# A change to a kernel

A Trainium2 kernel in raw Bass. Each change is traced through the code before it is run; then its result is given, and at the end why.

## The inputs

The reference program's inputs, by name, type and shape:

~~~text
L0_attn_a_x: float32 [16, 512, 128]
L0_attn_a_w_in: float32 [384, 128]
L0_attn_a_b_in: float32 [384]
L0_attn_a_w_out: float32 [128, 128]
L0_attn_a_b_out: float32 [128]
L0_attn_b_Wqkv: float32 [384, 128]
L0_attn_b_Wo: float32 [128, 128]
L0_attn_b_log_xi: float32 [16]
L0_attn_b_pi_gate_logit: float32 [16]
L0_attn_b_e_gate_logit: float32 [16]
L0_ffn_gate_w: float32 [16, 128]
L0_ffn_Wg: float32 [16, 256, 128]
L0_ffn_Wu: float32 [16, 256, 128]
L0_ffn_Wd: float32 [16, 128, 256]
L0_ffn_Ws_g: float32 [256, 128]
L0_ffn_Ws_u: float32 [256, 128]
L0_ffn_Ws_d: float32 [128, 256]
~~~

## The kernel

This version passes the check below. Parts that the changes do not touch are left out, as marked.

~~~python
from contextlib import ExitStack
import math
import numpy as np
import concourse.bass as bass
from concourse import mybir
F32 = mybir.dt.float32
BF16 = mybir.dt.bfloat16
U32 = mybir.dt.uint32
I32 = mybir.dt.int32
ALU = mybir.AluOpType
ACT = mybir.ActivationFunctionType
AX = mybir.AxisListType
P = 128
B, N, D = 16, 512, 128
H, DH = 16, 8
T = N // P
E, FE, CAP = 16, 256, 64
FJ = FE // P
EPS = 1e-5
MASKED = -1.0e30
STRIDE_A, SEG_A = 4, 64
# ... lines 22 to 27 left out
def need(eng, sem, value):
    if isinstance(value, int) and value <= 0:
        return
    eng.wait_ge(sem, value)
def need_apart(eng, sem, value, least):
    if isinstance(value, int):
        return need(eng, sem, value)
    at = eng.to_reg(value)
    eng.wait_ge(sem, least)
    eng.wait_ge(sem, at)
class Count:
    def __init__(self, sem, per_turn):
        self.sem, self.per_turn = sem, per_turn
# ... lines 41 to 45 left out
    def wait(self, eng):
        eng.wait_ge(self.sem, self.base + self.n)
    def wait_apart(self, eng):
        need_apart(eng, self.sem, self.base + self.n, self.n)
    def end(self, what):
        assert self.n == self.per_turn, (what, self.n, self.per_turn)
def live(m, count):
    return not isinstance(m, int) or 0 <= m < count
def pipeline(eng, body, count, peel, drain):
    for n in range(peel):
        body(n, n % 2, n // 2)
    with eng.Fori(peel // 2, count // 2) as j:
        body(2 * j, 0, j)
        body(2 * j + 1, 1, j)
    for n in range(count, count + drain):
# ... lines 61 to 66 stand in the diff
    with ExitStack() as ctx:
        def sb(name, shape, dt=F32):
            return ctx.enter_context(nc.sbuf_tensor(f"{tag}_{name}", shape, dt))
        def sem(name):
            return ctx.enter_context(nc.semaphore(f"{tag}_{name}"))
        ps = ctx.enter_context(nc.psum_tensor(f"{tag}_ps", [P, 8, 512], F32))
        ident = sb("ident", [P, P])
        xr = sb("xr", [P, B * T, D])
        gw = sb("gw", [P, E])
        wsh = sb("wsh", [P, 2 * FE])
        wdsh = sb("wdsh", [P, FJ, D])
        stats = sb("stats", [P, 2, T, 6])
        mv = sb("mv", [P, 2, T, 2])
        ve = sb("ve", [P, 2, T])
# ... lines 81 to 88 stand in the diff
        pr = sb("pr", [P, 2, T, P])
        red = sb("red", [P, B * T])
        rows = sb("rows", [P, 2, N])
        top = sb("top", [P, 2, CAP])
        pos = sb("pos", [P, 2, CAP], U32)
        topd = sb("topd", [P, 2, 2, CAP])
        posd = sb("posd", [P, 2, 2, CAP])
        roff_i = sb("roff_i", [P, 1], I32)
# ... lines 97 to 114 stand in the diff
        logits_read = sem("logits_read")
# ... lines 116 to 123 stand in the diff
        probs_ready = sem("probs_ready")
        rows_turned = sem("rows_turned")
        rows_ready = sem("rows_ready")
        top_ready = sem("top_ready")
        top_turned = sem("top_turned")
        tokens_ready = sem("tokens_ready")
        gathered = [sem(f"gathered{s}") for s in range(2)]
        w_loaded = [sem(f"w_loaded{s}") for s in range(2)]
        e_turned = sem("e_turned")
        xgT_ready = sem("xgT_ready")
        e_gu = sem("e_gu")
        e_gelu = sem("e_gelu")
        e_h = sem("e_h")
        e_down = sem("e_down")
# ... lines 138 to 177 stand in the diff
            nc.gpsimd.memset(ident[:], 0.0).then_inc(pool_setup, 1)
            nc.gpsimd.memset(expo[:], -0.5).then_inc(pool_setup, 1)
            nc.gpsimd.iota(roff_i[:], [[0, 1]], base=0, channel_multiplier=1).then_inc(pool_setup, 1)
            pool.wait_ge(pool_setup, 3)
            nc.gpsimd.affine_select(out=ident[:], in_=ident[:], compare_op=ALU.not_equal, fill=1.0, base=0,
                                    pattern=[[-1, P]], channel_multiplier=1).then_inc(pool_setup, 1)
            def rstd_step(n, s, half):
                if live(n, B):
# ... lines 186 to 331 stand in the diff
                    chain.wait_apart(dve)
                    for t in range(T):
# ... lines 334 to 368 stand in the diff
                at[0] += 1
                dve.wait_ge(vchain, at[0])
            dve.wait_ge(logits_read, B)
            link(nc.vector.tensor_reduce(red[:], lg[:, :, :], AX.X, ALU.max))
            nc.vector.tensor_tensor(lg[:, :, :], lg[:, :, :], red[:].unsqueeze(2).to_broadcast([P, B * T, E]),
                                    ALU.subtract).then_inc(shifted, 1)
            dve.wait_ge(exped, 1)
            link(nc.vector.tensor_reduce(red[:], lg[:, :, :], AX.X, ALU.add))
            link(nc.vector.reciprocal(red[:], red[:]))
            for g in range(2):
                half_b = slice(g * B // 2 * T, (g + 1) * B // 2 * T)
                last = nc.vector.tensor_tensor(
                    pr[:, g, :, :].rearrange("p t (b e) -> p b t e", e=E),
                    lg[:, half_b, :].rearrange("p (b t) e -> p b t e", t=T),
                    red[:, half_b].rearrange("p (b t) -> p b t", t=T).unsqueeze(3).to_broadcast([P, B // 2, T, E]),
                    ALU.mult)
            last.then_inc(probs_ready, 1)
            dve.wait_ge(pool_setup, 4)
            link(nc.vector.tensor_scalar(roff_i[:], roff_i[:], int(math.log2(E)), int(math.log2(N)),
                                         ALU.logical_shift_right, ALU.logical_shift_left))
# ... lines 389 to 395 stand in the diff
                    last = nc.vector.max(top[:, g, at8], rows[:, g, :])
                    last.then_inc(vchain, 1)
                    at[0] += 1
                for g in range(2):
                    dve.wait_ge(vchain, at[0] - 1 + g)
                    nc.vector.max_index(pos[:, g, at8], top[:, g, at8], rows[:, g, :]).then_inc(vchain, 1)
                at[0] += 2
                if r < CAP // 8 - 1:
                    for g in range(2):
                        dve.wait_ge(vchain, at[0] - 1 + g)
                        nc.vector.match_replace(rows[:, g, :], top[:, g, at8], rows[:, g, :], -1.0)\
                            .then_inc(vchain, 1)
                    at[0] += 2
                dve.wait_ge(vchain, at[0])
            for g in range(2):
                for a in range(2):
                    nc.vector.tensor_copy(topd[:, g, a, :], top[:, g, :])
                    last = nc.vector.tensor_scalar(posd[:, g, a, :], pos[:, g, :], roff[:, g:g + 1], None, ALU.add)
            last.then_inc(top_ready, 1)
            dve.wait_ge(top_turned, 1)
            tok_v = tokens[:].rearrange("p (e k) -> p e k", k=PAIRS)
# ... lines 417 to 447 stand in the diff
        self.filled0, self.read0, self.first_slot = filled0, read0, first_slot
        self.least = least or self
        self.uses = [u for u in now if u[1]]
        self.uses_before = [u for u in before if u[1]]
        self.at = {label: k for k, (label, _) in enumerate(self.uses)}
    def slot(self, label):
        return (self.first_slot + self.at[label]) % 3
    def filled(self, label):
        return self.filled0 + self.at[label] + 1
    def read(self, label):
        k = self.at[label]
        reader = self.uses[k][1]
        return reader, self.read0[reader] + sum(r == reader for _, r in self.uses[:k + 1])
# ... lines 461 to 464 left out
    def freed(self, label):
        k = self.at[label] - 3
# ... lines 467 to 471 left out
def attention_block(nc, tag, src, dst, turns, w_qkv, w_o, causal_tiles, bias=None, gates=None, keep=None):
# ... lines 473 to 480 left out
    for half in range(2):
# ... lines 482 to 549 left out
        before = [counts(j) for j in range(-2, i)]
# ... lines 551 to 567 left out
    with ExitStack() as ctx:
        def sb(name, shape, dt=F32):
            return ctx.enter_context(nc.sbuf_tensor(f"{tag}_{name}", shape, dt))
        def sem(name):
            return ctx.enter_context(nc.semaphore(f"{tag}_{name}"))
        ps = ctx.enter_context(nc.psum_tensor(f"{tag}_ps", [P, 8, 512], F32))
        ident = sb("ident", [P, P])
# ... lines 575 to 580 left out
        xr = sb("xr", [P, turns * T, D])
        stats = sb("stats", [P, T, 6])
        mv = sb("mv", [P, T, 2])
        ve = sb("ve", [P, T])
        expo = sb("expo", [P, T])
        rstd = sb("rstd", [P, T])
        xn = sb("xn", [P, T, D])
        xnT = sb("xnT", [P, T * P])
# ... lines 589 to 608 left out
        x_loaded = sem("x_loaded")
        vchain = sem("vchain")
# ... lines 611 to 613 left out
        rstd_ready = sem("rstd_ready")
        xn_ready = sem("xn_ready")
# ... lines 616 to 627 left out
        y_stored = sem("y_stored")
# ... lines 629 to 649 left out
        def wait_read(eng, step, label):
            reader, count = step.read(label)
            eng.wait_ge(psum_read[reader], count)
        @block.sync
        def _(sp):
            def load(j):
                sp.dma_start(xr[:, bass.ds(j * T, T), :], src(j)).then_inc(x_loaded, 16)
            load(0)
            sp.dma_start(wqkv[:], w_qkv).then_inc(consts_loaded, 16)
            sp.dma_start(wo[:], w_o).then_inc(consts_loaded, 16)
# ... lines 660 to 663 left out
            else:
                sp.dma_start(brow[:], bias).then_inc(consts_loaded, 16)
            if keep:
                sp.dma_start(*keep).then_inc(kept, 16)
            sp.sem_inc(y_free, 1)
            def work(step):
                i = step.i
                for label, _ in step.now:
                    if label == "stats":
                        if not isinstance(i, int) or i > -2:
                            sp.wait_ge(x_loaded, 16 * (i + 2))
                            load(i + 2)
                    elif label == "proj":
                        wait_read(sp, step, "proj")
                        sp.dma_start(dst(i - 1), y[:, :, :]).then_inc(y_stored, 16)
                        sp.wait_ge(y_stored, 16 * i)
                        sp.sem_inc(y_free, 1)
            run(sp, work)
            if keep:
                sp.wait_ge(kept, 16)
        @block.gpsimd
        def _(pool):
            nc.gpsimd.memset(expo[:], -0.5).then_inc(pool_setup, 1)
            nc.gpsimd.memset(ident[:], 0.0).then_inc(pool_setup, 1)
# ... lines 688 to 705 left out
            nc.gpsimd.tensor_copy(identb[:], ident[:]).then_inc(pool_setup, 1)
# ... lines 707 to 723 left out
            def work(step):
                i, j, odd = step.i, step.i + 2, step.odd
                labels = [label for label, _ in step.now]
                if "aggregate" in labels:
                    pool.wait_ge(var_ready, j + 1)
                    nc.gpsimd.tensor_tensor(rstd[:], ve[:], expo[:], ALU.pow).then_inc(rstd_ready, 1)
# ... lines 730 to 755 left out
        def _(act):
# ... lines 757 to 764 left out
            def work(step):
                i, odd = step.i, step.odd
                for label, reader in step.now:
# ... lines 768 to 787 left out
                    elif label[:3] == "qkv":
# ... lines 789 to 792 left out
                        nc.scalar.activation(qkv[:, odd, 2 * c:2 * c + 2, :],
                                             here.rearrange("p (a x) -> p a x", a=2)[:, :, 0:3 * D],
                                             ACT.Copy).then_inc(psum_read["act"], 1)
                    elif label == "oT":
                        nc.scalar.activation(oT[:], here[:, 0:T * P], ACT.Copy).then_inc(psum_read["act"], 1)
                    else:
                        out, turn = {"k0": (kT, odd), "k1": (kT, 1 - odd), "r0": (qT, odd), "r1": (qT, odd)}[label]
                        c = int(label[1])
                        nc.scalar.activation(out[:, turn, 4 * c:4 * c + 4, :],
                                             here.bitcast(BF16).rearrange("p (a x) -> p a x", a=4),
                                             ACT.Copy).then_inc(psum_read["act"], 1)
            run(act, work)
        @block.tensor
        def _(pe):
# ... lines 807 to 818 left out
            def work(step):
                i, odd, least = step.i, step.odd, step.least.i
                for label, reader in step.now:
# ... lines 822 to 852 left out
                    kind, number = label.rstrip("0123456789"), int("0" + label.lstrip("abcdefghijklmnopqrstuvwxyzTN"))
                    if kind in ("k", "q", "r"):
# ... lines 855 to 861 left out
                        for pair in range(4 * number, 4 * number + 4):
                            for t in range(T):
                                at = ((pair % 4) * T + t) * P
# ... lines 865 to 895 left out
                    elif kind == "sums":
                        need_apart(pe, ot_copied, 2 * i, 2 * least)
                        for b, sets in enumerate(BANKS):
                            for t in range(T):
                                at = 512 * (t // 2) + ((t % 2) * H + 4 * sets[0]) * (DH + 1)
# ... lines 901 to 917 left out
        def _(dve):
            if whole:
                at = [0]
                def link(ins):
                    ins.then_inc(setup_chain, 1)
                    at[0] += 1
                    dve.wait_ge(setup_chain, at[0])
# ... lines 925 to 998 left out
            def work(step):
# ... lines 1000 to 1002 left out
                for label, reader in step.now:
                    if label == "stats":
                        chain.turn(j)
                        dve.wait_ge(x_loaded, 16 * (j + 1))
                        for t in range(T):
                            chain.add(nc.vector.bn_stats(stats[:, t, :], tile(t)))
                    elif label == "aggregate":
# ... lines 1010 to 1013 left out
                        nc.vector.tensor_scalar(ve[:], mv[:, :, 1], EPS, None, ALU.add).then_inc(var_ready, 1)
                    elif label == "xn":
                        dve.wait_ge(rstd_ready, j + 1)
# ... lines 1017 to 1019 left out
                        last.then_inc(xn_ready, 1)
# ... lines 1021 to 1054 left out
                    elif label == "xnT":
                        nc.vector.tensor_copy(xnT[:], here[:, 0:T * P]).then_inc(psum_read["dve"], 1)
# ... lines 1057 to 1061 left out
                    elif label == "sums":
# ... lines 1063 to 1067 left out
                        nc.vector.tensor_tensor(on[:, :, :].rearrange("p (a t) (h e) -> p a (t h) e", a=2, e=DH),
                                                sums[:, :, :, 0:DH],
                                                osum[:, :, :].unsqueeze(3).to_broadcast([P, 2, T // 2 * H, DH]),
                                                ALU.mult).then_inc(psum_read["dve"], 1)
                    elif label == "proj":
                        dve.wait_ge(y_free, i)
                        nc.vector.tensor_tensor(y[:, :, :], here[:, 0:T * D].rearrange("p (t d) -> p t d", d=D),
                                                xr[:, bass.ds((i - 1) * T, T), :], ALU.add)\
                            .then_inc(psum_read["dve"], 1)
            run(dve, work)
def kernel(**inputs):
# ... lines 1079 to 1082 left out
    def put(name, a):
        a = np.ascontiguousarray(a)
        arrays[name] = a
        return nc.dram_tensor(name, a.shape, mybir.dt.from_np(a.dtype), kind="ExternalInput").ap()
    g = {k: np.asarray(v) for k, v in inputs.items()}
    x = put("x", g["L0_attn_a_x"])
    gate = put("gate_wT", g["L0_ffn_gate_w"].T)
    f = "L0_ffn_"
    wd = g[f + "Wd"].transpose(0, 2, 1).reshape(E, FJ, P, D).transpose(0, 2, 1, 3).reshape(E, P, FJ * D)
    w_exp = put("w_exp", np.concatenate([g[f + "Wg"].transpose(0, 2, 1), g[f + "Wu"].transpose(0, 2, 1), wd], axis=2))
    w_sh = put("w_sh", np.concatenate([g[f + "Ws_g"].T, g[f + "Ws_u"].T], axis=1))
    wd_sh = put("wd_sh", g[f + "Ws_d"].T)
    f = "L0_attn_a_"
    wa = put("wa_inT", g[f + "w_in"].T)
    oa = put("wa_outT", g[f + "w_out"].T)
    bias = put("bias_a", np.concatenate([g[f + "b_in"], g[f + "b_out"]])[None, :])
    f = "L0_attn_b_"
    wb = put("wb_inT", g[f + "Wqkv"].T)
    ob = put("wb_outT", g[f + "Wo"].T)
    gates = [put(n, g[f + n]) for n in ("log_xi", "pi_gate_logit", "e_gate_logit")]
    out = nc.dram_tensor("out", (B, N, D), F32, kind="ExternalOutput").ap()
    xn = nc.dram_tensor("xn", (B, N, D), F32, kind="Internal").ap()
    x1, x2, x3 = (nc.dram_tensor(f"x{n}", (B, N, D), F32, kind="Internal").ap() for n in (1, 2, 3))
    every4, every4_out = (a.rearrange("b (p r) d -> p b r d", r=STRIDE_A) for a in (x, x1))
    others, others_out = (a.rearrange("b (p r) d -> (b p) (r d)", r=STRIDE_A)[:, D:] for a in (x, x1))
    attention_block(nc, "a", lambda i: every4[:, bass.ds(i * T, T), 0, :],
                    lambda i: every4_out[:, bass.ds(i * T, T), 0, :], B // T, wa, oa, False, bias=bias,
                    keep=(others_out, others))
    moe_block(nc, "f1", x1, x2, xn, gate, w_exp, w_sh, wd_sh)
    attention_block(nc, "b", lambda i: x2[i].rearrange("(t p) d -> p t d", p=P),
                    lambda i: x3[i].rearrange("(t p) d -> p t d", p=P), B, wb, ob, True, gates=gates)
    moe_block(nc, "f2", x3, out, xn, gate, w_exp, w_sh, wd_sh)
    r = _run(nc, [arrays], core_ids=[0])
    return r.results[0]["out"]
~~~

## The check

Each version is built for the chip and then run in the instruction-level simulator with its race detector on. The run must end, and the outputs must be finite and agree with the reference within bounds. A version can fail by a data race, a semaphore race, a deadlock, NaN or inf, wrong values, a read of memory that it has not written, or a refusal by the build. The simulator fills memory that was never written with NaN and refuses most reads of bytes that still belong to an earlier tile. The race detector takes semaphore waits and drains, with what follows from them, as order. Queue order serves between TensorE's matmuls and transposes, except in the row-tile case below; on another engine it does not order a compute instruction's write after an earlier compute instruction's read, whatever the distance. It also counts as data races, when nothing orders them, two engines on one PSUM bank and 32-partition quadrant, reads included; two matmuls from different row tiles of one tiling mode into one bank and quadrant; and two Pool instructions in which different Q7 cores both read or both write the same 16 partitions, the cores being counted from each operand's start partition. A wait on an engine's compute instruction covers its earlier compute instructions. Most reads of SBUF or PSUM bytes last written under another tensor's name are refused, padding included.

## Change 1, to the kernel above

~~~diff
--- before.py
+++ after.py
@@ -61,6 +61,8 @@
         body(n, n % 2, n // 2)
 def moe_block(nc, tag, src, dst, xn_dram, gate_w, w_exp, w_sh, wd_sh):
     UNITS = 2 * FJ
+    EARLY = 4
+    AHEAD = 12
     PAIRS = B // 2
     xn_rows = xn_dram.rearrange("b n d -> (b n) d")
     dst_rows = dst.rearrange("b n d -> (b n) d")
@@ -81,8 +83,10 @@
         expo = sb("expo", [P, T])
         rstd = sb("rstd", [P, 2, T])
         xn = sb("xn", [P, 2, T, D])
+        xn_again = sb("xn_again", [P, 2, T, D])
         xnT = sb("xnT", [P, 2, N])
         gel = sb("gel", [P, 2, 512])
+        up = sb("up", [P, 2, 512])
         hT = sb("hT", [P, 2, FJ, 2 * 512])
         y = sb("y", [P, 2, T, D])
         lg = sb("lg", [P, B * T, E])
@@ -97,18 +101,19 @@
         roff = sb("roff", [P, 2])
         tokens = sb("tokens", [P, E * PAIRS], U32)
         weight = sb("weight", [P, E, PAIRS])
-        xg = sb("xg", [P, 2, PAIRS, D])
+        xg = sb("xg", [P, E, PAIRS, D])
         xgT = sb("xgT", [P, 2, 1024])
         wexp = sb("wexp", [P, 2, 2 * FE + FJ * D])
         eo = sb("eo", [P, 2, PAIRS, D])
         consts_loaded = sem("consts_loaded")
-        x_loaded = sem("x_loaded")
+        x_loaded = [sem(f"x_loaded{s}") for s in range(2)]
         pool_setup = sem("pool_setup")
         vchain = sem("vchain")
         var_ready = sem("var_ready")
         rstd_ready = sem("rstd_ready")
         xn_ready = sem("xn_ready")
         xn_stored = [sem(f"xn_stored{s}") for s in range(2)]
+        xn_back = [sem(f"xn_back{s}") for s in range(2)]
         turned = sem("turned")
         xnT_ready = sem("xnT_ready")
         logits_done = sem("logits_done")
@@ -116,8 +121,11 @@
         gu_done = sem("gu_done")
         gelu_done = sem("gelu_done")
         h_ready = sem("h_ready")
+        h_early = sem("h_early")
         down_done = sem("down_done")
+        y_copied = sem("y_copied")
         y_ready = sem("y_ready")
+        y_early = sem("y_early")
         y_stored = [sem(f"y_stored{s}") for s in range(2)]
         shifted = sem("shifted")
         exped = sem("exped")
@@ -138,40 +146,60 @@
         eo_ready = sem("eo_ready")
         scattered = sem("scattered")
         block = ctx.enter_context(nc.Block())
+        def wait_h(eng, n, j):
+            if isinstance(n, int) and n < EARLY:
+                need(eng, h_early, FJ * n + j + 1 if n >= 0 else 0)
+            else:
+                eng.wait_ge(h_ready, FJ * (n - EARLY) + j + 1)
+        def wait_y(eng, n):
+            if isinstance(n, int) and n < EARLY:
+                need(eng, y_early, n + 1)
+            else:
+                eng.wait_ge(y_ready, n - EARLY + 1)
         @block.sync
         def _(sp):
+            def load_x(b, s):
+                sp.dma_start(xr[:, bass.ds(b * T, T), :],
+                             src[b].rearrange("(t p) d -> p t d", p=P)).then_inc(x_loaded[s], 16)
+            load_x(0, 0)
+            load_x(1, 1)
             sp.dma_start(gw[:], gate_w).then_inc(consts_loaded, 16)
             sp.dma_start(wsh[:], w_sh).then_inc(consts_loaded, 16)
             sp.dma_start(wdsh[:], wd_sh.rearrange("(j p) d -> p j d", p=P)).then_inc(consts_loaded, 16)
-            def load_x(b):
-                sp.dma_start(xr[:, bass.ds(b * T, T), :],
-                             src[b].rearrange("(t p) d -> p t d", p=P)).then_inc(x_loaded, 16)
+            def norm_step(n, s, half):
+                if live(n + 2, B):
+                    sp.wait_ge(x_loaded[s], 16 * (half + 1))
+                    load_x(n + 2, s)
+                sp.wait_ge(xn_ready, n + 1)
+                sp.dma_start(xn_dram[n].rearrange("(t p) d -> p t d", p=P), xn[:, s, :, :])\
+                    .then_inc(xn_stored[s], 16)
+            norm_step(0, 0, 0)
+            norm_step(1, 1, 0)
+            with sp.Fori(1, B // 2 - 1) as j:
+                norm_step(2 * j, 0, j)
+                norm_step(2 * j + 1, 1, j)
+            norm_step(B - 2, 0, B // 2 - 1)
+            norm_step(B - 1, 1, B // 2 - 1)
+            def expert_load(n, s, half):
+                need(sp, e_down, n - 1)
+                sp.dma_start(wexp[:, s, :], w_exp[n]).then_inc(w_loaded[s], 16)
+            for s in range(2):
+                expert_load(s, s, 0)
+                sp.wait_ge(xn_stored[s], 16 * B // 2)
             def shared_step(n, s, half):
-                if live(n + 1, B):
-                    need(sp, x_loaded, 16 * (n + 1))
-                    load_x(n + 1)
                 if live(n, B):
-                    sp.wait_ge(xn_ready, n + 1)
-                    sp.dma_start(xn_dram[n].rearrange("(t p) d -> p t d", p=P), xn[:, s, :, :])\
-                        .then_inc(xn_stored[s], 16)
-                m = n - 2
+                    need(sp, turned, B + n - 1 if not isinstance(n, int) or n >= 2 else 0)
+                    sp.dma_start(xn_again[:, s, :, :], xn_dram[n].rearrange("(t p) d -> p t d", p=P))\
+                        .then_inc(xn_back[s], 16)
+                m, ms = n - 3, 1 - s
                 if live(m, B):
-                    sp.wait_ge(y_ready, m + 1)
-                    sp.dma_start(dst[m].rearrange("(t p) d -> p t d", p=P), y[:, s, :, :])\
-                        .then_inc(y_stored[s], 16)
-            load_x(0)
-            for n in range(4):
-                shared_step(n, n % 2, n // 2)
-            with sp.Fori(2, B // 2 - 1) as j:
-                shared_step(2 * j, 0, j)
-                shared_step(2 * j + 1, 1, j)
-            for n in range(B - 2, B + 2):
-                shared_step(n, n % 2, n // 2)
-            def expert_load(n, s, half):
-                if live(n, E):
-                    need(sp, e_down, n - 1)
-                    sp.dma_start(wexp[:, s, :], w_exp[n]).then_inc(w_loaded[s], 16)
-            pipeline(sp, expert_load, E, 2, 0)
+                    wait_y(sp, m)
+                    sp.dma_start(dst[m].rearrange("(t p) d -> p t d", p=P), y[:, ms, :, :])\
+                        .then_inc(y_stored[ms], 16)
+            pipeline(sp, shared_step, B, EARLY + 4, 3)
+            with sp.Fori(1, E // 2) as j:
+                expert_load(2 * j, 0, j)
+                expert_load(2 * j + 1, 1, j)
             sp.wait_ge(scattered, 16 * PAIRS * E)
         @block.gpsimd
         def _(pool):
@@ -186,146 +214,237 @@
                     pool.wait_ge(var_ready, n + 1)
                     nc.gpsimd.tensor_tensor(rstd[:, s, :], ve[:, s, :], expo[:], ALU.pow).then_inc(rstd_ready, 1)
             pipeline(pool, rstd_step, B, 2, 0)
+            for n in range(EARLY + 1):
+                for j in range(FJ):
+                    if n < EARLY:
+                        if j == 0:
+                            need(pool, down_done, n - 1)
+                        pool.wait_ge(gelu_done, FJ * n + j + 1)
+                        nc.gpsimd.tensor_tensor(hT[:, n % 2, j, 0:512], gel[:, j, :], up[:, j, :], ALU.mult)\
+                            .then_inc(h_early, 1)
+                    if j == 0 and n > 0:
+                        pool.wait_ge(y_copied, n)
+                        y_m = y[:, (n - 1) % 2, :, :]
+                        nc.gpsimd.tensor_tensor(y_m, y_m, xr[:, (n - 1) * T:n * T, :], ALU.add).then_inc(y_early, 1)
             pool.wait_ge(tokens_ready, 1)
             for s in range(2):
                 pool.wait_ge(xn_stored[s], 16 * B // 2)
-                pool.wait_ge(y_stored[s], 16 * B // 2)
             def indices(e, k):
                 return bass.IndirectOffsetOnAxis(ap=tokens[:, e * PAIRS + k:e * PAIRS + k + 1], axis=0)
-            def gather(e):
-                need(pool, e_turned, e - 1)
-                for k in range(PAIRS):
-                    nc.gpsimd.indirect_dma_start(xg[:, e % 2, k, :], None, xn_rows, indices(e, k))\
+            def gather(e, pairs):
+                if pairs[0] == 0:
+                    need(pool, gathered[e % 2], 16 * PAIRS * (e // 2))
+                for k in pairs:
+                    nc.gpsimd.indirect_dma_start(xg[:, e, k, :], None, xn_rows, indices(e, k))\
                         .then_inc(gathered[e % 2], 16)
-            gather(0)
-            gather(1)
+            for e in range(AHEAD):
+                gather(e, range(PAIRS))
+            for s in range(2):
+                pool.wait_ge(y_stored[s], 16 * B // 2)
             for e in range(E):
-                if e + 2 < E:
-                    gather(e + 2)
                 pool.wait_ge(eo_ready, e + 1)
                 need(pool, scattered, 16 * PAIRS * e)
                 for k in range(PAIRS):
                     nc.gpsimd.indirect_dma_start(dst_rows, indices(e, k), eo[:, e % 2, k, :], None,
                                                  compute_op=ALU.add).then_inc(scattered, 16)
+                if AHEAD + e // 2 < E:
+                    gather(AHEAD + e // 2, range(e % 2 * PAIRS // 2, (e % 2 + 1) * PAIRS // 2))
         @block.scalar
         def _(act):
-            def shared_step(n, s, half):
-                if not live(n, B):
-                    return
-                act.wait_ge(turned, n + 1)
-                need(act, gu_done, FJ * (n - 1))
+            def norm_step(n, s, half):
+                if live(n, B):
+                    act.wait_ge(turned, n + 1)
+                    need(act, logits_done, n - 1)
+                    nc.scalar.activation(xnT[:, s, :], ps[:, s, :], ACT.Copy).then_inc(xnT_ready, 1)
+                m, ms = n - 1, 1 - s
+                if live(m, B):
+                    act.wait_ge(logits_done, m + 1)
+                    nc.scalar.activation(lg[:, bass.ds(m * T, T), :],
+                                         ps[:, 2 + ms, 0:T * E].rearrange("p (t e) -> p t e", e=E), ACT.Copy)\
+                        .then_inc(logits_read, 1)
+            pipeline(act, norm_step, B, 4, 1)
+            def copy_turned(n, s):
+                act.wait_ge(turned, B + n + 1)
+                if isinstance(n, int) and n < 2:
+                    act.wait_ge(logits_done, B)
+                else:
+                    act.wait_ge(gu_done, FJ * (n - 1))
                 nc.scalar.activation(xnT[:, s, :], ps[:, 0, :], ACT.Copy).then_inc(xnT_ready, 1)
+            def shared_step(n, s, half, early, last_batch=False):
                 for j in range(FJ):
                     act.wait_ge(gu_done, FJ * n + j + 1)
-                    need(act, h_ready, FJ * (n - 1) + j + 1)
-                    nc.scalar.activation(gel[:, j, :], ps[:, 2 + 2 * j, :], ACT.Gelu).then_inc(gelu_done, 1)
-            pipeline(act, shared_step, B, 4, 0)
+                    wait_h(act, n - 1, j)
+                    last = nc.scalar.activation(gel[:, j, :], ps[:, 2 + 2 * j, :], ACT.Gelu)
+                    if early:
+                        last = nc.scalar.activation(up[:, j, :], ps[:, 3 + 2 * j, :], ACT.Copy)
+                    last.then_inc(gelu_done, 1)
+                    if j == 0 and not last_batch:
+                        copy_turned(n + 1, 1 - s)
+                    if j == 0 and isinstance(n, int) and 0 < n <= EARLY:
+                        act.wait_ge(down_done, n)
+                        need(act, y_stored[1 - s], 16 * (half + s - 1))
+                        nc.scalar.activation(y[:, 1 - s, :, :], ps[:, 6, :].rearrange("p (t d) -> p t d", d=D),
+                                             ACT.Copy).then_inc(y_copied, 1)
             act.wait_ge(shifted, 1)
             nc.scalar.activation(lg[:, :, :], lg[:, :, :], ACT.Exp).then_inc(exped, 1)
-            def expert_step(n, s, half):
-                if not live(n, E):
-                    return
+            copy_turned(0, 0)
+            for n in range(EARLY + 2):
+                shared_step(n, n % 2, n // 2, n < EARLY)
+            with act.Fori(EARLY // 2 + 1, B // 2 - 1) as j:
+                shared_step(2 * j, 0, j, False)
+                shared_step(2 * j + 1, 1, j, False)
+            shared_step(B - 2, 0, B // 2 - 1, False)
+            shared_step(B - 1, 1, B // 2 - 1, False, True)
+            def copy_gathered(n, s):
                 act.wait_ge(e_turned, n + 1)
                 need(act, e_gu, UNITS * (n - 1))
                 nc.scalar.activation(xgT[:, s, :].rearrange("p (a c) -> p a c", a=2), ps[:, 0:2, :], ACT.Copy)\
                     .then_inc(xgT_ready, 1)
+            def expert_step(n, s, last_expert=False):
                 for u in range(UNITS):
                     act.wait_ge(e_gu, UNITS * n + u + 1)
-                    if u >= 2 or not isinstance(n, int) or n > 0:
+                    if isinstance(n, int) and n == 0 and u < 2:
+                        wait_h(act, B - 1, FJ - 1)
+                    else:
                         act.wait_ge(e_h, UNITS * n + u - 1)
-                    elif n == 0:
-                        act.wait_ge(h_ready, FJ * B)
                     nc.scalar.activation(gel[:, u % 2, :], ps[:, 2 + 2 * (u % 2), :], ACT.Gelu).then_inc(e_gelu, 1)
-            pipeline(act, expert_step, E, 2, 0)
+                    if u == UNITS - 2 and not last_expert:
+                        copy_gathered(n + 1, 1 - s)
+            copy_gathered(0, 0)
+            expert_step(0, 0)
+            expert_step(1, 1)
+            with act.Fori(1, E // 2 - 1) as j:
+                expert_step(2 * j, 0)
+                expert_step(2 * j + 1, 1)
+            expert_step(E - 2, 0)
+            expert_step(E - 1, 1, True)
         @block.tensor
         def _(pe):
             pe.wait_ge(pool_setup, 4)
             pe.wait_ge(consts_loaded, 48)
-            def shared_step(n, s, half):
+            def norm_step(n, s, half):
                 if live(n, B):
                     pe.wait_ge(xn_ready, n + 1)
-                    need(pe, xnT_ready, n)
+                    need(pe, xnT_ready, n - 1)
                     for t in range(T):
-                        last = nc.tensor.transpose(ps[:, 0, t * P:(t + 1) * P], xn[:, s, t, :], ident[:])
+                        last = nc.tensor.transpose(ps[:, s, t * P:(t + 1) * P], xn[:, s, t, :], ident[:])
                     last.then_inc(turned, 1)
                 m, ms = n - 1, 1 - s
                 if live(m, B):
-                    pe.wait_ge(h_ready, FJ * (m + 1))
-                    need(pe, y_ready, m - 1)
+                    pe.wait_ge(xnT_ready, m + 1)
+                    need(pe, logits_read, m - 1)
                     for t in range(T):
-                        for j in range(FJ):
-                            last = nc.tensor.matmul(ps[:, 6 + ms, t * D:(t + 1) * D],
-                                                    hT[:, ms, j, t * P:(t + 1) * P], wdsh[:, j, :],
-                                                    start=(j == 0), stop=(j == FJ - 1))
-                    last.then_inc(down_done, 1)
-                if live(n, B):
-                    pe.wait_ge(xnT_ready, n + 1)
-                    need(pe, logits_read, n)
+                        last = nc.tensor.matmul(ps[:, 2 + ms, t * E:(t + 1) * E], xnT[:, ms, t * P:(t + 1) * P],
+                                                gw[:], start=True, stop=True)
+                    last.then_inc(logits_done, 1)
+            pipeline(pe, norm_step, B, 4, 1)
+            def turn_rows():
+                pe.wait_ge(xnT_ready, B)
+                pe.wait_ge(probs_ready, 1)
+                for g in range(2):
                     for t in range(T):
-                        last = nc.tensor.matmul(ps[:, 1, t * E:(t + 1) * E], xnT[:, s, t * P:(t + 1) * P], gw[:],
-                                                start=True, stop=True)
-                    last.then_inc(logits_done, 1)
+                        last = nc.tensor.transpose(ps[:, 1 + 6 * g, t * P:(t + 1) * P], pr[:, g, t, :], ident[:])
+                last.then_inc(rows_turned, 1)
+            def turn_top():
+                pe.wait_ge(top_ready, 1)
+                for g in range(2):
+                    nc.tensor.transpose(ps[:, 1, g * P:(g + 1) * P],
+                                        topd[:, g, :, :].rearrange("p a c -> p (a c)"), ident[:])
+                    last = nc.tensor.transpose(ps[:, 1, (2 + g) * P:(3 + g) * P],
+                                               posd[:, g, :, :].rearrange("p a c -> p (a c)"), ident[:])
+                last.then_inc(top_turned, 1)
+            def turn_again(n, s, loads):
+                pe.wait_ge(xn_back[s], 16 * loads)
+                need(pe, xnT_ready, B + n)
+                for t in range(T):
+                    last = nc.tensor.transpose(ps[:, 0, t * P:(t + 1) * P], xn_again[:, s, t, :], ident[:])
+                last.then_inc(turned, 1)
+            def down(m, ms):
+                wait_h(pe, m, FJ - 1)
+                wait_y(pe, m - 1)
+                for t in range(T):
                     for j in range(FJ):
-                        need(pe, h_ready, FJ * (n - 1) + j + 1)
-                        for half_w in range(2):
-                            last = nc.tensor.matmul(ps[:, 2 + 2 * j + half_w, :],
-                                                    wsh[:, half_w * FE + j * P:half_w * FE + (j + 1) * P],
-                                                    xnT[:, s, :], start=True, stop=True)
-                        last.then_inc(gu_done, 1)
-            pipeline(pe, shared_step, B, 4, 2)
-            pe.wait_ge(probs_ready, 1)
-            for g in range(2):
-                for t in range(T):
-                    last = nc.tensor.transpose(ps[:, g, t * P:(t + 1) * P], pr[:, g, t, :], ident[:])
-            last.then_inc(rows_turned, 1)
-            pe.wait_ge(top_ready, 1)
-            for g in range(2):
-                nc.tensor.transpose(ps[:, 2, g * P:(g + 1) * P],
-                                    topd[:, g, :, :].rearrange("p a c -> p (a c)"), ident[:])
-                last = nc.tensor.transpose(ps[:, 3, g * P:(g + 1) * P],
-                                           posd[:, g, :, :].rearrange("p a c -> p (a c)"), ident[:])
-            last.then_inc(top_turned, 1)
-            def expert_step(n, s, half):
-                if live(n, E):
-                    pe.wait_ge(gathered[s], 16 * PAIRS * (half + 1))
-                    need(pe, xgT_ready, n)
-                    if isinstance(n, int) and n == 0:
-                        pe.wait_ge(tokens_ready, 1)
-                    for k in range(PAIRS):
-                        last = nc.tensor.transpose(ps[:, k // 4, (k % 4) * P:(k % 4 + 1) * P], xg[:, s, k, :],
-                                                   ident[:])
-                    last.then_inc(e_turned, 1)
-                m, ms = n - 1, 1 - s
-                if live(m, E):
-                    pe.wait_ge(e_h, UNITS * (m + 1))
-                    need(pe, eo_ready, m)
-                    for k in range(PAIRS):
-                        for j in range(FJ):
-                            last = nc.tensor.matmul(ps[:, 6 + k // 4, (k % 4) * D:(k % 4 + 1) * D],
-                                                    hT[:, ms, j, k * P:(k + 1) * P],
-                                                    wexp[:, ms, 2 * FE + j * D:2 * FE + (j + 1) * D],
-                                                    start=(j == 0), stop=(j == FJ - 1))
-                    last.then_inc(e_down, 1)
-                if live(n, E):
-                    pe.wait_ge(xgT_ready, n + 1)
-                    pe.wait_ge(w_loaded[s], 16 * (half + 1))
-                    for u in range(UNITS):
-                        a, j = u // FJ, u % FJ
-                        if u >= 2 or not isinstance(n, int) or n > 0:
-                            pe.wait_ge(e_h, UNITS * n + u - 1)
-                        for half_w in range(2):
-                            last = nc.tensor.matmul(ps[:, 2 + 2 * (u % 2) + half_w, :],
-                                                    wexp[:, s, half_w * FE + j * P:half_w * FE + (j + 1) * P],
-                                                    xgT[:, s, a * 512:(a + 1) * 512], start=True, stop=True)
-                        last.then_inc(e_gu, 1)
-            pipeline(pe, expert_step, E, 2, 2)
+                        last = nc.tensor.matmul(ps[:, 6, t * D:(t + 1) * D], hT[:, ms, j, t * P:(t + 1) * P],
+                                                wdsh[:, j, :], start=(j == 0), stop=(j == FJ - 1))
+                last.then_inc(down_done, 1)
+            def shared_step(n, s, half, last_batch=False):
+                pe.wait_ge(xnT_ready, B + n + 1)
+                if isinstance(n, int) and n == 0:
+                    pe.wait_ge(logits_read, B)
+                for j in range(FJ):
+                    wait_h(pe, n - 1, j)
+                    for half_w in range(2):
+                        last = nc.tensor.matmul(ps[:, 2 + 2 * j + half_w, :],
+                                                wsh[:, half_w * FE + j * P:half_w * FE + (j + 1) * P],
+                                                xnT[:, s, :], start=True, stop=True)
+                    last.then_inc(gu_done, 1)
+                    if j == 0 and not last_batch:
+                        turn_again(n + 1, 1 - s, half + s + 1)
+                    if j == 0 and not (isinstance(n, int) and n == 0):
+                        down(n - 1, 1 - s)
+            turn_rows()
+            turn_again(0, 0, 1)
+            for n in range(EARLY):
+                shared_step(n, n % 2, n // 2)
+            turn_top()
+            shared_step(EARLY, 0, EARLY // 2)
+            shared_step(EARLY + 1, 1, EARLY // 2)
+            with pe.Fori(EARLY // 2 + 1, B // 2 - 1) as j:
+                shared_step(2 * j, 0, j)
+                shared_step(2 * j + 1, 1, j)
+            shared_step(B - 2, 0, B // 2 - 1)
+            shared_step(B - 1, 1, B // 2 - 1, True)
+            down(B - 1, 1)
+            def turn_expert(n):
+                pe.wait_ge(gathered[n % 2], 16 * PAIRS * (n // 2 + 1))
+                if n == 0:
+                    pe.wait_ge(xnT_ready, 2 * B)
+                    pe.wait_ge(tokens_ready, 1)
+                need(pe, xgT_ready, n)
+                for k in range(PAIRS):
+                    last = nc.tensor.transpose(ps[:, k // 4, (k % 4) * P:(k % 4 + 1) * P], xg[:, n, k, :], ident[:])
+                last.then_inc(e_turned, 1)
+            def down_expert(m, ms):
+                pe.wait_ge(e_h, UNITS * (m + 1))
+                if m == 0:
+                    wait_y(pe, B - 1)
+                    pe.wait_ge(rows_ready, 1)
+                need(pe, eo_ready, m)
+                for k in range(PAIRS):
+                    for j in range(FJ):
+                        last = nc.tensor.matmul(ps[:, 6 + k // 4, (k % 4) * D:(k % 4 + 1) * D],
+                                                hT[:, ms, j, k * P:(k + 1) * P],
+                                                wexp[:, ms, 2 * FE + j * D:2 * FE + (j + 1) * D],
+                                                start=(j == 0), stop=(j == FJ - 1))
+                last.then_inc(e_down, 1)
+            turn_expert(0)
+            for n in range(E):
+                s = n % 2
+                pe.wait_ge(xgT_ready, n + 1)
+                pe.wait_ge(w_loaded[s], 16 * (n // 2 + 1))
+                for u in range(UNITS):
+                    a, j = u // FJ, u % FJ
+                    if n == 0 and u < 2:
+                        wait_h(pe, B - 1, u)
+                    else:
+                        pe.wait_ge(e_h, UNITS * n + u - 1)
+                    for half_w in range(2):
+                        last = nc.tensor.matmul(ps[:, 2 + 2 * (u % 2) + half_w, :],
+                                                wexp[:, s, half_w * FE + j * P:half_w * FE + (j + 1) * P],
+                                                xgT[:, s, a * 512:(a + 1) * 512], start=True, stop=True)
+                    last.then_inc(e_gu, 1)
+                    if u == 0 and n > 0:
+                        down_expert(n - 1, 1 - s)
+                    if u == UNITS - 2 and n + 1 < E:
+                        turn_expert(n + 1)
+            down_expert(E - 1, (E - 1) % 2)
         @block.vector
         def _(dve):
             chain = Count(vchain, 2 * T)
-            def shared_step(n, s, half):
+            def norm_step(n, s, half):
                 if live(n, B):
                     chain.turn(n)
-                    dve.wait_ge(x_loaded, 16 * (n + 1))
+                    dve.wait_ge(x_loaded[s], 16 * (half + 1))
                     for t in range(T):
                         chain.add(nc.vector.bn_stats(stats[:, s, t, :], xr[:, bass.ds(n * T + t, 1), :]
                                                      .rearrange("p a d -> p (a d)")))
@@ -334,35 +453,19 @@
                         chain.add(nc.vector.bn_aggr(mv[:, s, t, :], stats[:, s, t, :]))
                     chain.wait(dve)
                     nc.vector.tensor_scalar(ve[:, s, :], mv[:, s, :, 1], EPS, None, ALU.add).then_inc(var_ready, 1)
-                    dve.wait_ge(rstd_ready, n + 1)
-                    need(dve, turned, n - 1)
-                    need(dve, xn_stored[s], 16 * half)
-                    for t in range(T):
-                        last = nc.vector.tensor_scalar(xn[:, s, t, :], xr[:, bass.ds(n * T + t, 1), :]
-                                                       .rearrange("p a d -> p (a d)"),
-                                                       mv[:, s, t, 0:1], rstd[:, s, t:t + 1],
-                                                       ALU.subtract, ALU.mult)
-                    last.then_inc(xn_ready, 1)
                     chain.end("normalisation")
                 m, ms = n - 1, 1 - s
                 if live(m, B):
-                    dve.wait_ge(logits_done, m + 1)
-                    nc.vector.tensor_copy(lg[:, bass.ds(m * T, T), :],
-                                          ps[:, 1, 0:T * E].rearrange("p (t e) -> p t e", e=E))\
-                        .then_inc(logits_read, 1)
-                    need(dve, down_done, m - 1)
-                    for j in range(FJ):
-                        dve.wait_ge(gelu_done, FJ * m + j + 1)
-                        nc.vector.tensor_tensor(hT[:, ms, j, 0:512], gel[:, j, :], ps[:, 3 + 2 * j, :], ALU.mult)\
-                            .then_inc(h_ready, 1)
-                m, ms = n - 2, s
-                if live(m, B):
-                    dve.wait_ge(down_done, m + 1)
-                    if not isinstance(half, int) or half >= 2:
-                        dve.wait_ge(y_stored[ms], 16 * (half - 1))
-                    nc.vector.tensor_tensor(y[:, ms, :, :], ps[:, 6 + ms, :].rearrange("p (t d) -> p t d", d=D),
-                                            xr[:, bass.ds(m * T, T), :], ALU.add).then_inc(y_ready, 1)
-            pipeline(dve, shared_step, B, 4, 2)
+                    dve.wait_ge(rstd_ready, m + 1)
+                    need(dve, turned, m - 1)
+                    need(dve, xn_stored[ms], 16 * (half + s - 1))
+                    for t in range(T):
+                        last = nc.vector.tensor_scalar(xn[:, ms, t, :], xr[:, bass.ds(m * T + t, 1), :]
+                                                       .rearrange("p a d -> p (a d)"),
+                                                       mv[:, ms, t, 0:1], rstd[:, ms, t:t + 1],
+                                                       ALU.subtract, ALU.mult)
+                    last.then_inc(xn_ready, 1)
+            pipeline(dve, norm_step, B, 4, 1)
             at = [2 * T * B]
             def link(ins):
                 ins.then_inc(vchain, 1)
@@ -389,7 +492,11 @@
             for g in range(2):
                 link(nc.vector.tensor_scalar(roff[:, g:g + 1], roff_i[:], float(g * B // 2 * N), None, ALU.add))
             dve.wait_ge(rows_turned, 1)
-            link(nc.vector.tensor_copy(rows[:], ps[:, 0:2, :]))
+            nc.vector.tensor_copy(rows[:, 0, :], ps[:, 1, :]).then_inc(vchain, 1)
+            nc.vector.tensor_copy(rows[:, 1, :], ps[:, 7, :]).then_inc(rows_ready, 1)
+            at[0] += 1
+            dve.wait_ge(vchain, at[0])
+            dve.wait_ge(rows_ready, 1)
             for r in range(CAP // 8):
                 at8 = slice(8 * r, 8 * r + 8)
                 for g in range(2):
@@ -417,31 +524,55 @@
             for g in range(2):
                 for a in range(2):
                     rows_a = slice(a * CAP, (a + 1) * CAP)
-                    for bank, out in ((2, weight), (3, tok_v)):
-                        v = ps[rows_a, bank, g * P:(g + 1) * P].rearrange("p (k a e) -> p a e k", a=2, e=E)
+                    for c, out in ((0, weight), (2, tok_v)):
+                        v = ps[rows_a, 1, (c + g) * P:(c + g + 1) * P].rearrange("p (k a e) -> p a e k", a=2, e=E)
                         last = nc.vector.tensor_copy(out[rows_a, :, g * 4:(g + 1) * 4], v[:, a, :, :])
                         link(last)
             nc.vector.tensor_copy(red[:, 0:1], red[:, 1:2]).then_inc(tokens_ready, 1)
-            def expert_step(n, s, half):
-                m, ms = n - 1, 1 - s
-                if live(m, E):
-                    dve.wait_ge(e_down, m + 1)
-                    if not isinstance(m, int) or m >= 2:
-                        dve.wait_ge(scattered, 16 * PAIRS * (m - 1))
-                    for c in range(2):
-                        last = nc.vector.tensor_tensor(
-                            eo[:, ms, 4 * c:4 * c + 4, :], ps[:, 6 + c, :].rearrange("p (k d) -> p k d", d=D),
-                            weight[:, bass.ds(m, 1), 4 * c:4 * c + 4].rearrange("p a k -> p (a k)")
-                            .unsqueeze(2).to_broadcast([P, 4, D]), ALU.mult)
-                    last.then_inc(eo_ready, 1)
-                if live(n, E):
-                    need(dve, e_down, n - 1)
-                    for u in range(UNITS):
-                        a, j = u // FJ, u % FJ
-                        dve.wait_ge(e_gelu, UNITS * n + u + 1)
-                        nc.vector.tensor_tensor(hT[:, s, j, a * 512:(a + 1) * 512], gel[:, u % 2, :],
-                                                ps[:, 3 + 2 * (u % 2), :], ALU.mult).then_inc(e_h, 1)
-            pipeline(dve, expert_step, E, 4, 2)
+            def add_x(m, ms, stores):
+                dve.wait_ge(down_done, m + 1)
+                dve.wait_ge(y_stored[ms], 16 * stores)
+                nc.vector.tensor_tensor(y[:, ms, :, :], ps[:, 6, :].rearrange("p (t d) -> p t d", d=D),
+                                        xr[:, bass.ds(m * T, T), :], ALU.add).then_inc(y_ready, 1)
+            def shared_step(n, s, half):
+                dve.wait_ge(down_done, n - 1)
+                for j in range(FJ):
+                    dve.wait_ge(gelu_done, FJ * n + j + 1)
+                    nc.vector.tensor_tensor(hT[:, s, j, 0:512], gel[:, j, :], ps[:, 3 + 2 * j, :], ALU.mult)\
+                        .then_inc(h_ready, 1)
+                    if j == 0 and not (isinstance(n, int) and n == EARLY):
+                        add_x(n - 1, 1 - s, half + s - 1)
+            shared_step(EARLY, 0, EARLY // 2)
+            shared_step(EARLY + 1, 1, EARLY // 2)
+            with dve.Fori(EARLY // 2 + 1, B // 2) as j:
+                shared_step(2 * j, 0, j)
+                shared_step(2 * j + 1, 1, j)
+            add_x(B - 1, 1, B // 2 - 1)
+            def weigh(m, ms):
+                dve.wait_ge(e_down, m + 1)
+                if not isinstance(m, int) or m >= 2:
+                    dve.wait_ge(scattered, 16 * PAIRS * (m - 1))
+                for c in range(2):
+                    last = nc.vector.tensor_tensor(
+                        eo[:, ms, 4 * c:4 * c + 4, :], ps[:, 6 + c, :].rearrange("p (k d) -> p k d", d=D),
+                        weight[:, bass.ds(m, 1), 4 * c:4 * c + 4].rearrange("p a k -> p (a k)")
+                        .unsqueeze(2).to_broadcast([P, 4, D]), ALU.mult)
+                last.then_inc(eo_ready, 1)
+            def expert_step(n, s):
+                need(dve, e_down, n - 1)
+                for u in range(UNITS):
+                    a, j = u // FJ, u % FJ
+                    dve.wait_ge(e_gelu, UNITS * n + u + 1)
+                    nc.vector.tensor_tensor(hT[:, s, j, a * 512:(a + 1) * 512], gel[:, u % 2, :],
+                                            ps[:, 3 + 2 * (u % 2), :], ALU.mult).then_inc(e_h, 1)
+                    if u == 0 and not (isinstance(n, int) and n == 0):
+                        weigh(n - 1, 1 - s)
+            for n in range(4):
+                expert_step(n, n % 2)
+            with dve.Fori(2, E // 2) as j:
+                expert_step(2 * j, 0)
+                expert_step(2 * j + 1, 1)
+            weigh(E - 1, 1)
 class Step:
     def __init__(self, i, odd, now, before, filled0, read0, first_slot, least=None):
         self.i, self.odd, self.now, self.before = i, odd, now, before
~~~

### Trace

1. Hunks in order.
 - Constants EARLY=4 and AHEAD=12.
 - New SBUF `xn_again` and `up`; `xg` grows from 2 to 16 experts.
 - Semaphores: `x_loaded` split by slot; new `xn_back`, `h_early`, `y_copied`, `y_early`; `rows_ready`, already declared, is now used.
 - SP: norm pass, two expert loads, second pass reloading xn and storing y, remaining expert loads.
 - Pool: hT products and y adds for batches 0..3, 12 experts gathered ahead, the rest between scatters.
 - ACT: copies xnT (banks 0/1) and logits (2/3), then shared and expert steps.
 - PE: split into norm, shared and expert passes; rows in banks 1/7, top in bank 1, down in bank 6.
 - DVE: norm lags one batch, rows copy is split, shared work starts at batch 4.

2. Space. Large items per partition: xr 32768, xg 65536, hT 16384, xgT 8192, eo 8192, wexp 6144, ten 4096-byte tensors (xn, xn_again, xnT, gel, up, y, lg, pr, rows make nine, so 36864; ten was one too many). With about 8.3 KB of small ones the sum is near 182 KB, below the 208 KiB usable that the Trainium skill's SBUF page gives. It fits.

3. SP norm pass. Loads 0 and 1 go to separate semaphores. Step n waits `x_loaded[s]` at 16*(half+1) before load n+2, so one load per semaphore is in flight. Steps 2..13 in the Fori issue loads 4..15; steps 14 and 15 issue none. Each `xn_stored[s]` reaches 128 = 16*B//2.

4. DVE norm. Step n adds 4 bn_stats and 4 bn_aggr, which is 8 = 2*T; after 16 turns vchain is 128, matching `at = [2 * T * B]`. Can `bn_aggr(n)` overwrite `mv[s]` while xn(n-2) reads it? The chain wait on bn_stats(n) stands between, and a wait on a compute instruction covers earlier compute instructions of the engine. The same wait precedes the `ve` write, so Pool's new `rstd[s]` is also behind that read. DVE waited `rstd_ready` n-1 in step n-1, so `ve[s]` is free too. For xn(m), `turned` m-1 and `xn_stored[ms]` 16*(half+s-1): n=2 gives m=1, 0 stores; n=3 gives m=2, 16; n=16 gives m=15, 16*7. All equal m//2 stores.

5. PE and ACT norm. Turn n writes bank s after `xnT_ready` n-1, so copy n-2 has read it. Logits m write bank 2+ms after `logits_read` m-1, so batch m-2 is read. ACT overwrites `xnT[s]` after `logits_done` n-1. The drain step 16 handles m=15. DVE still waits `logits_read` B before the softmax, so the writer's move to ACT is covered.

6. Rows and top. `turn_rows` writes banks 1 and 7 after `xnT_ready` 16, when ACT has read bank 1. DVE copies both with vchain and `rows_ready`, and waits both before `max`. `turn_top` writes bank 1 after `top_ready`, later than the rows reads. Columns are top at g*P and pos at (2+g)*P; the reader uses c=0 for weight and c=2 for tokens, which agrees. Bank 1 is next written by `turn_expert(0)` after `tokens_ready`; bank 7 by `down_expert(0)` after `rows_ready`.

7. Second-pass loads. `xn_again[s]` is reloaded after `turned` B+n-1, which is turn n-2. SP has waited all `xn_stored`, so the DRAM read is ordered. PE waits 16*(half+s+1) loads: turn 1 gives 16, turn 2 gives 32 on slot 0 (n=1: 0+1+1=2). Bank 0 is guarded by `xnT_ready` B+n. `copy_turned` for 0 and 1 waits `logits_done` 16, later ones `gu_done` 2(n-1), so xnT slots are free. Copies total 16, and `xnT_ready` ends at 32.

8. Early batches. ACT writes gel and up, with the increment on up; Pool waits `gelu_done` 2n+j+1. Is `up` overwritten early? `wait_h(act, n-1, j)` waits `h_early` 2(n-1)+j+1. Pool overwrites hT slot n%2 after `down_done` n-1. ACT copies bank 6 for n=1..4 after `down_done` n; y waits 0, 0, 16, 16 match stores of m-2. Pool adds after `y_copied` n, PE's next down waits `y_early`, and SP stores after `y_early` m+1. Pool's n=4 trip does only the add for m=3, so both sides count 4. Pool never touches PSUM, as the Trainium skill's PSUM page requires.

9. Cyclic wait? At n=2 PE issues gu j=0, turn 3, then down(1), needing h(1,1) and y 0. Pool adds y 0 in its trip 1 at j=0, before h(1,1). ACT after gelu(2,0) copies turn 3, then waits `down_done` 2. Pool's h(1,1) needs ACT's gelu(1,1), issued already. ACT at n=3 needs store 0; SP needs only turn 1 for load 3 before it. No cycle.

10. Handover to DVE. PE `turn_top` waits on top-k, which does not need batch 4. DVE batch 4 waits `down_done` 3 and `gelu_done` 9, and writes hT[0] after batch 2 was read. `add_x(4,0,2)` waits 32 on slot 0: stores 0 and 2. `add_x(5,1,2)` is stores 1 and 3; `add_x(15,1,7)` is 112. SP's `wait_y(4)` is `y_ready` 1; its Fori starts at m=5, so the runtime branch always means the late semaphore. PE's and ACT's Fori start at n=6, also safe. In late batches ACT reads banks 2/4 and DVE 3/5; in early ones ACT reads both. PE overwrites after h of the same unit.

11. Gathers. Each `xg[:, e]` is written once. Expert e waits `gathered[e%2]` at 128*(e//2), so two experts never mix on one semaphore. Experts 12..15 are gathered in halves at e=(0,1),(2,3),(4,5),(6,7). Expert 15 needs eo_ready 8, which precedes PE's turn 15: no cycle. The `y_stored` waits moved behind the gathers but still stand before the first scatter.

12. Expert pass. `turn_expert(0)` waits `xnT_ready` 32 for bank 0. Units 0 and 1 of expert 0 wait h of batch 15 for banks 2..5. `down_expert(0)` waits y of batch 15 for bank 6. ACT gel reuse waits `e_h` 4n+u-1. DVE's hT for experts 0 and 1 needs downs 14 and 15 finished: `add_x(15)` waited `down_done` 16. ACT `copy_gathered(n+1)` at u=2 meets PE's turn at u=2, before PE's u=3 wait on `e_h` 4n+2, which DVE supplies from e_gelu already issued. `weigh(n-1)` waits e_down n, issued after gu u=0. Expert loads 2..15 wait e_down n-1, so the wexp slot is free.

13. Forecast. No fault was found. The riskiest access is ACT and DVE sharing bank 6 and the y slots at the batch 3 to 4 handover; `wait_y(pe, 3)` and `y_stored[0] >= 32` close it. What remains is the unseen lines of Count and the builder.

Verdict before the run: it passes the check (chance of passing: 88 in 100).

### Result

The version passed the check.

## Why change 1 passed

A near version deadlocked:

~~~text
DeadlockException: Deadlock detected!
simulate(): machine quiescent with 33 timeline(s) still parked — deadlock:
  core 0 I-1153: parked on SemWait { wait: SyncWait { sync_type: semaphore, id: 112, ant_name: Some("f1_turned"), wait_mode: sem_ge_imm, wait_value: Some(17), wait_reg: None }, receive_overhead_ns: 4 }
  core 0 I-135: parked on SemWait { wait: SyncWait { sync_type: semaphore, id: 112, ant_name: Some("f1_turned"), wait_mode: sem_ge_imm, wait_value: Some(17), wait_reg: None }, receive_overhead_ns: 0 }
[cut]
~~~

From that version to this one (the hunks that bear on the fault; 12 others are left out):

~~~diff
--- before.py
+++ after.py
@@ -274,4 +286,6 @@
                         nc.scalar.activation(y[:, 1 - s, :, :], ps[:, 6, :].rearrange("p (t d) -> p t d", d=D),
                                              ACT.Copy).then_inc(y_copied, 1)
+            act.wait_ge(shifted, 1)
+            nc.scalar.activation(lg[:, :, :], lg[:, :, :], ACT.Exp).then_inc(exped, 1)
             copy_turned(0, 0)
             for n in range(EARLY + 2):
~~~

The easiest place to break is the handover between the norm pass and the second pass. PE runs `turn_rows()` before `turn_again(0, 0, 1)`, so `turned` can pass 16 only after `probs_ready`. DVE raises `probs_ready` after `dve.wait_ge(exped, 1)`, and only ACT raises `exped`.

ACT then waits for `turned` 17 in `copy_turned(0, 0)`. In the passing version it first runs `act.wait_ge(shifted, 1)` and the Exp. Those need only the 16 `logits_read` increments of the norm pass, so the chain opens.

The near version has no Exp at this place, and the diff shows none removed elsewhere. There `exped` stays 0, DVE parks before `probs_ready`, and PE parks in `turn_rows()`. `turned` stops at 16.

The message shows two waits on `f1_turned` at 17, which fits `copy_turned(0, 0)` on ACT and, likely, SP's load at n=2 (16 + 2 - 1); it names no engine.

The deciding rule comes from the code: a wait whose only increment is missing never ends. It would hang on a chip as well, though that was not run.

The trace in hindsight. The forecast was right. Steps 6 to 12 close the slot, bank and count risks with values that recount correctly: 32 and 112 for `y_stored`, 32 for `xnT_ready`, and 4 each for `y_early` and `y_copied`.

The gap is in step 9. It looked for a cycle only inside the early batches and never followed `shifted`, `exped`, `probs_ready` and `turned` 17 across ACT, DVE and PE, which is where the near version stopped. Step 4 leans on left-out lines of `Count`, as step 13 admits. The pass settles that doubt for the simulator.

To carry over. When a pass is split and one engine's later work is queued behind another's transposes, follow each one-shot semaphore from its only increment to its wait, and check that the incrementing instruction exists and stands before any wait that depends on it.
